# A change to a kernel

A Trainium2 kernel in raw Bass for eight cores. Each change is traced through the code before it is run; then its result is given, and at the end why.

## The inputs

From the reference program:

~~~python
kernel_name = 'mk_hybrid_d1_jaxref_1024_02ed6e'
~~~

The reference program's inputs, by name, type and shape, before any split over the cores:

~~~text
L0_attn_a_x: float32 [16, 2048, 1024]
L0_attn_a_Wq: float32 [1024, 1024]
L0_attn_a_bq: float32 [1024]
L0_attn_a_Wk: float32 [1024, 1024]
L0_attn_a_bk: float32 [1024]
L0_attn_a_Wv: float32 [1024, 1024]
L0_attn_a_bv: float32 [1024]
L0_attn_a_Wo: float32 [1024, 1024]
L0_attn_b_Wq: float32 [1024, 1024]
L0_attn_b_Wk: float32 [1024, 1024]
L0_attn_b_Wv: float32 [1024, 1024]
L0_attn_b_Wo: float32 [1024, 1024]
L0_attn_b_bo: float32 [1024]
L0_ffn_Wp1: float32 [1024, 128]
L0_ffn_bp1: float32 [128]
L0_ffn_Wp2: float32 [128, 8]
L0_ffn_bp2: float32 [8]
L0_ffn_W1: float32 [8, 1024, 2048]
L0_ffn_b1: float32 [8, 2048]
L0_ffn_W2: float32 [8, 2048, 1024]
L0_ffn_b2: float32 [8, 1024]
L0_ffn_Wo: float32 [1024, 1024]
L0_ffn_bo: float32 [1024]
~~~

## The kernel

This version passes the check below. Parts that the changes do not touch are left out, as marked.

~~~python
import numpy as np
from contextlib import ExitStack
import concourse.bass as bass
import concourse.mybir as mybir
from concourse.bass_utils import run_bass_kernel_spmd
from concourse.bass_core_rust import IndirectOffsetOnAxis
F32 = mybir.dt.float32
BF16 = mybir.dt.bfloat16
I32 = mybir.dt.int32
ALU = mybir.AluOpType
AX = mybir.AxisListType
AF = mybir.ActivationFunctionType
B, S, D = 16, 2048, 1024
H, HD = 16, 64
NSEQ = 2
NT = S // 128
NG = S // 512
NCH = D // 128
FF = 2048
NFC = FF // 128
NEXP, NAV = 8, 128
INV_SCALE_A = 1.0 / 32.0
SCALE_B = float(64 ** -0.25)
EPS_LN = 1e-5
EPS_B = 1e-6
TWO_PI_HI = float(np.float32(2 * np.pi))
TWO_PI_LO = float(2 * np.pi - np.float64(np.float32(2 * np.pi)))
KB = 1024
SEMS = (
# ... lines 30 to 99 left out
    def __init__(self):
        self.at = {}
        self.n = {}
        self.known = False
    def again(self):
        self.n = {}
        self.known = True
    def N(self, sem, key=None, by=1):
        self.n[sem] = self.n.get(sem, 0) + by
        if key is not None:
            self.at[sem, key] = self.n[sem]
        return by
    def V(self, sem, key):
        return self.at[sem, key] if self.known else self.at.get((sem, key), 1)
    def last(self, sem):
        return self.n[sem]
def emit(nc, T):
    N, V, last = T.N, T.V, T.last
    es = ExitStack()
    xin = nc.dram_tensor("xin", [NSEQ, S, D], F32, kind="ExternalInput")
    yout = nc.dram_tensor("yout", [NSEQ, S, D], F32, kind="ExternalOutput")
    xs = nc.dram_tensor("xs", [NSEQ, S, D], F32, kind="Internal")
    wks = nc.dram_tensor("wks", [128, NCH, D], BF16, kind="Internal")
# ... lines 123 to 132 left out
    ]:
        dr[name] = nc.dram_tensor(name, shape, F32, kind="ExternalInput")
    sm = {name: es.enter_context(nc.semaphore(name)) for name in SEMS}
    place = [16512]
    def sb(name, shape, dt=F32):
        n = 4 if dt in (F32, I32) else 2
        for k in shape[1:]:
            n *= k
        t = nc.alloc_sbuf_tensor_at(name, shape, dt, offset=place[0])
        place[0] += (n + 31) // 32 * 32
        assert place[0] <= nc.sbuf_usable_end, name
        return t
# ... lines 145 to 161 left out
    def put(off, name, shape, dt=F32):
        place[0] = area + int(off * KB)
        return sb(name, shape, dt)
# ... lines 165 to 168 left out
    w_k = put(80, "a_wk", [128, NCH, D], BF16)
# ... lines 170 to 200 left out
    def layer(n, w1, w2, wo, h, xnT, rs, bo, xn, xt, more):
        f = Layer()
        f.w1 = [put(w1[i], f"w1s{n}{i}", [128, NCH, FF], BF16) for i in range(2)]
        f.w2 = [[put(o[i], f"w2s{n}{s}{i}", [128, 8, D], BF16) for i in range(2)]
                for s, o in enumerate((w2, (w1[0], w1[0] + 16)))]
        f.wo = put(wo, f"wof{n}", [128, NCH, D], BF16)
        f.h = put(h, f"h_sb{n}", [128, NFC, 512], BF16)
# ... lines 208 to 214 left out
    F_ = {1: layer(1, (0, 64), (136, 48), 32, 96, (152, 112), 120, 128, 132, 160, 192),
# ... lines 216 to 235 left out
    R_ = {(1, 0): router_place("a", 180, 184), (1, 1): router_place("f1", 200, 196),
# ... lines 237 to 248 left out
    kmin = sb("kmin", [128, D])
    qn_ = sb("qn_", [128, 2, D], BF16)
    ek = put(176, "ek", [128, D], BF16)
    kp = sb("kp", [128, 2, D], BF16)
    vb = sb("vb", [128, 2, D], BF16)
    qts = sb("qts", [128, 2, NCH, 128], BF16)
    cn = sb("cn", [128, 2, NCH, 128], BF16)
    af = sb("af", [128, 2, NCH, 128], BF16)
    bbo_bc = sb("bbo_bc", [128, D])
    mx16 = sb("mx16", [128, H])
    sm16 = sb("sm16", [128, H])
    kk = sb("kk", [128, 2, NCH])
    rk = sb("rk", [128, 2, NCH])
    def extra(j):
        return (j - 9) // 2 if j in (9, 11, 13, 15) else None
    def b_slot(k):
        return (k + 4) % 6
    wide = [es.enter_context(nc.psum_tensor(f"wide{i}", [128, 2, 512], F32)) for i in range(2)]
    bank = [es.enter_context(nc.psum_tensor(f"bank{i}", [128, 512], F32)) for i in range(4, 8)]
    half = [wide[0][:, 0, :], wide[0][:, 1, :], wide[1][:, 0, :], wide[1][:, 1, :]] + [b[:] for b in bank]
    def flip(i):
        return half[i].bitcast(BF16).rearrange("p (c t) -> p c t", c=NCH)
    def dsrc(n, s):
        return {"a": xin, "f": xs, "b": xs}[PH[n]][s]
    def ddst(n, s):
        return yout[s] if n == len(PH) - 1 else xs[s]
    def rows(ap, t):
        return ap[t * 128:(t + 1) * 128, :]
    PH = ("a", "f", "b", "f")
    def ln_buf(s, t):
        return t % 4 if s == 0 else 1 if t < 8 else 1 + t % 2
    def o_buf(s, t):
        return 0 if t < 12 else ((0, 2, 3, 0), (0, 1, 2, 3))[s][t - 12]
    def ln_sem(s, t):
        return "lnv" if s == 1 and t < 8 else "lna"
    def pool_init(g):
        g.memset(ident[:], 0.0).then_inc(sm["const"], N("const"))
        g.memset(psw[:], 0.0).then_inc(sm["const"], N("const"))
        g.memset(mask2[:], 1.0).then_inc(sm["const"], N("const"))
        g.memset(sels[:], 0.0).then_inc(sm["const"], N("const"))
        g.wait_ge(sm["const"], last("const"))
        g.affine_select(out=ident[:], in_=ident[:], compare_op=ALU.not_equal,
                        fill=1.0, base=0, pattern=[[-1, 128]], channel_multiplier=1)
        p3 = psw[:].rearrange("p (i two) -> p i two", two=2)
        g.affine_select(out=p3[:, :, 0], in_=p3[:, :, 0], compare_op=ALU.not_equal,
                        fill=-1.0, base=-1, pattern=[[-2, 64]], channel_multiplier=1)
        g.affine_select(out=p3[:, :, 1], in_=p3[:, :, 1], compare_op=ALU.not_equal,
                        fill=1.0, base=0, pattern=[[-2, 64]], channel_multiplier=1)
        g.affine_select(out=mask2[:, 0:1], in_=mask2[:, 0:1], compare_op=ALU.is_ge,
                        fill=0.0, base=63, pattern=[[0, 1]], channel_multiplier=-1)
        for b in range(NG):
            s4 = sels[:, b, :].rearrange("p (h i two) -> p h i two", h=2, two=2)
            g.affine_select(out=s4, in_=s4, compare_op=ALU.not_equal, fill=1.0, base=-32 * b,
                            pattern=[[0, 2], [-1, 32], [0, 2]], channel_multiplier=1)
        g.memset(v_sb[:, 6:, :, 64:128], 1.0)
        g.memset(one1[:], 1.0)
        g.memset(mhalf[:], -0.5)
        g.memset(lnk[:], float(-np.log(SCALE_B)))
        g.iota(pos[:], pattern=[[1, 512]], base=0, channel_multiplier=0, allow_small_or_imprecise_dtypes=True)
        g.iota(rev8[:], pattern=[[-1, NEXP]], base=NEXP, channel_multiplier=0,
               allow_small_or_imprecise_dtypes=True)
        ins = g.iota(grid[:], pattern=[[128, NFC]], base=0, channel_multiplier=1,
               allow_small_or_imprecise_dtypes=True)
        ins.then_inc(sm["const"], N("const"))
        for b in range(NG):
            g.wait_ge(sm["const"], last("const"))
            g.memset(poff[32 * b:32 * b + 32, :], float(512 * b)).then_inc(sm["const"], N("const"))
        g.wait_ge(sm["const"], last("const"))
        f3 = frow[:].rearrange("p (b i) -> p b i", b=NG)
        for i in range(32):
            ins = g.memset(f3[:, :, i], float(np.float32(10000.0 ** (-i / 32.0))))
        ins.then_inc(sm["const"], N("const", "all"))
    def place(key):
        return 8 + key[1] if key[0] == 3 and key[1] < 4 else key[-1] % 8
    def pool_rstd(g, key):
        i = place(key)
        g.wait_ge(sm["lns"], V("lns", key))
        g.tensor_scalar(rn[:, i, 0:1], mv[:, i, 1:2], EPS_LN, None, ALU.add).then_inc(sm["lnr"], N("lnr"))
        g.wait_ge(sm["lnr"], last("lnr"))
        g.tensor_tensor(rn[:, i, 0:1], rn[:, i, 0:1], mhalf[:, 0:1], ALU.pow).then_inc(sm["lnr"], N("lnr"))
        g.wait_ge(sm["lnr"], last("lnr"))
        g.tensor_scalar(rn[:, i, 1:2], mv[:, i, 0:1], rn[:, i, 0:1], -1.0, ALU.mult, ALU.mult
                        ).then_inc(sm["lnr"], N("lnr", key))
    def load_w(g, n, nm, dst, src):
        for hf in range(2):
            g.dma_start(dst[:, hf * 4:hf * 4 + 4, :],
                        src.rearrange("(c p) j -> p c j", p=128)[:, hf * 4:hf * 4 + 4, :]
                        ).then_inc(sm[f"{nm}{hf}"], N(f"{nm}{hf}", n, 16))
    def pool_attn_a(g, n):
        load_w(g, n, "wk", w_k, dr["aWkT"])
        load_w(g, n, "wv", w_v, dr["aWvT"])
        load_w(g, n, "wq", w_q, dr["aWqT"])
        load_w(g, n, "wo", w_o, dr["aWoT"])
        for s in range(NSEQ):
# ... lines 343 to 359 left out
            if s == 0:
                g.wait_ge(sm["wks"], V("wks", n))
            g.memset(v_sb[:, 0:6, :, 64:128], 1.0).then_inc(sm["ones"], N("ones", s))
            for c in range(NCH):
# ... lines 364 to 380 left out
    def pool_cos(g, sem, key, c, g_):
        g.wait_ge(sm[sem], V(sem, key))
        prev = before_chunk(key, 2)
        if prev:
            g.wait_ge(sm["rope"], V("rope", prev))
        g.tensor_tensor(rt1[:, c % 2, :], raw[:, c % 2, :], cos_t[:, g_ * 512:(g_ + 1) * 512], ALU.mult
                        ).then_inc(sm["pt1"], N("pt1", key))
    CHUNKS = [(s, k, g_, c) for s in range(NSEQ) for k, g_ in
              [("k", 0), ("k", 1), ("k", 2), ("k", 3), ("q", 0), ("q", 1), ("q", 2), ("q", 3)]
              for c in range(NCH)]
    def before_chunk(key, by):
        i = CHUNKS.index(key) - by
        return CHUNKS[i] if i >= 0 else None
    def gather_w1(g, n, s, cs):
        for c in cs:
            g.indirect_dma_start(F_[n].w1[s][:, c, :], None, dr["fW1"][:],
                                 IndirectOffsetOnAxis(idxw1[:, s, c:c + 1], 0)
                                 ).then_inc(sm[f"g1{c}"], N(f"g1{c}", (n, s), 16))
            if c == NCH - 1:
                g.indirect_dma_start(b1f[:, s, :], None, dr["fb1r"][:], IndirectOffsetOnAxis(idxb[:, s:s + 1], 0)
                                     ).then_inc(sm["gb1"], N("gb1", (n, s), 16))
    def gather_w2(g, n, s, cs):
        for c in cs:
            if c >= 8:
                g.wait_ge(sm[f"g2{c % 8}"], V(f"g2{c % 8}", (n, s, c - 8)))
            g.indirect_dma_start(F_[n].w2[s][c // 8][:, c % 8, :], None, dr["fW2"][:],
                                 IndirectOffsetOnAxis(idxw2[:, s, c:c + 1], 0)
                                 ).then_inc(sm[f"g2{c % 8}"], N(f"g2{c % 8}", (n, s, c), 16))
            if c == NFC - 1:
                g.indirect_dma_start(b2f[:, s, :], None, dr["fb2r"][:], IndirectOffsetOnAxis(idxb[:, s:s + 1], 0)
                                     ).then_inc(sm["gb2"], N("gb2", (n, s), 16))
    def pool_router_ones(g, n, s):
        g.wait_ge(sm["rl3"], V("rl3", (n, s)))
        g.memset(R_[n, s].ones[:], 1.0).then_inc(sm["rpl"], N("rpl", (n, s, "ones")))
    def pool_router(g, n, s):
        r = R_[n, s]
        g.wait_ge(sm["rdv"], V("rdv", (n, s, "var")))
        g.tensor_tensor(r.var[:], r.var[:], mhalf[:, 0:1], ALU.pow).then_inc(sm["rpl"], N("rpl", (n, s, "rstd")))
    def pool_ffn(g, n):
        f = F_[n]
        if n == 1:
            g.wait_ge(sm["pv"], V("pv", (1, NG * NCH * NT - 1)))
            gather_w2(g, n, 0, range(8, NFC))
            g.wait_ge(sm["om"], V("om", (0, 1, NT - 1, 1)))
        g.wait_ge(sm["bo3"], V("bo3", n))
        load_w(g, n, "wo", f.wo, dr["fWo"])
# ... lines 427 to 460 left out
    def pool_attn_b(g, n):
# ... lines 462 to 465 left out
        for j in range(nj):
            if j % NT == 0:
                if j > 0:
                    g.wait_ge(sm["om"], V("om", (n, j - 2, 1)))
                g.memset(af[:, j % 2, :, 0:64], 0.0).then_inc(sm["az"], N("az", (n, j)))
            g.wait_ge(sm["lna"], V("lna", (n, j)))
            if j == 0:
                g.wait_ge(sm["bo"], V("bo", n))
# ... lines 474 to 493 left out
            if 0 <= i < 4:
                gather_w1(g, 3, 0, range(2 * i, 2 * i + 2))
            elif 4 <= i < 8:
                gather_w2(g, 3, 0, range(2 * i - 8, 2 * i - 6))
            elif i == 8:
                g.wait_ge(sm["bq_"], V("bq_", (n, nj - 1, 1)))
                gather_w2(g, 3, 0, range(8, NFC))
    def pool_program(g):
        pool_init(g)
        pool_attn_a(g, 0)
        pool_ffn(g, 1)
        pool_attn_b(g, 2)
        pool_ffn(g, 3)
    stores = [0]
    def load_x(sy, n, key, sem, dst, s, t):
        sy.dma_start(dst, rows(dsrc(n, s), t)).then_inc(sm[sem], N(sem, key, 16))
    def store_x(sy, n, key, src, s, t):
        i = stores[0] % 4
        if stores[0] >= 4:
            sy.wait_ge(sm[f"sd{i}"], last(f"sd{i}"))
        T.at["slot", key] = i
        sy.dma_start(rows(ddst(n, s), t), src).then_inc(sm[f"sd{i}"], N(f"sd{i}", key, 16))
        stores[0] += 1
    def stored(sy, key):
        i = T.at.get(("slot", key), 0)
        sy.wait_ge(sm[f"sd{i}"], V(f"sd{i}", key))
    def all_stored(sy):
        for i in range(4):
            sy.wait_ge(sm[f"sd{i}"], last(f"sd{i}"))
    def load_kv(sy, s, t):
        b = ln_buf(s, t)
        load_x(sy, 0, (0, s, t), f"ld{b}", x_buf[b], s, t)
    def load_o(sy, s, t):
        b = o_buf(s, t)
        load_x(sy, 0, (0, "o", s, t), f"ld{b}", x_buf[b], s, t)
    def store_o(sy, s, t):
        sy.wait_ge(sm["res"], V("res", (0, s, t, 1)))
        store_x(sy, 0, (0, s, t), x_buf[o_buf(s, t)], s, t)
    def load_router(sy, n, s):
        r = R_[n, s]
        sy.dma_start(r.xl[:], xs[s, S - 1:S, :].rearrange("o (c p) -> p (o c)", p=128),
                     allow_slow_non_contiguous=True).then_inc(sm["xl"], N("xl", (n, s), 16))
        sy.dma_start(r.wp1[:], dr["fWp1"].rearrange("(c p) f -> p c f", p=128)
                     ).then_inc(sm["rl0"], N("rl0", (n, s), 16))
        sy.dma_start(r.bp1[:], dr["fbp1"][:]).then_inc(sm["rl1"], N("rl1", (n, s), 16))
        sy.dma_start(r.wp2[:], dr["fWp2"][:]).then_inc(sm["rl2"], N("rl2", (n, s), 16))
        sy.dma_start(r.bp2[:], dr["fbp2"][0:1, :].partition_broadcast(128)
                     ).then_inc(sm["rl3"], N("rl3", (n, s), 16))
    def sp_attn_a(sy, n):
        sy.dma_start(bq_c[:], dr["abq_fm"][:]).then_inc(sm["bq"], N("bq", n, 16))
        sy.dma_start(bk_c[:], dr["abk_fm"][:]).then_inc(sm["bk"], N("bk", n, 16))
        for t in range(NT):
            if t > 3:
                sy.wait_ge(sm["lna"], V("lna", (n, 0, t - 4)))
            load_kv(sy, 0, t)
            if t == 8:
                for hf in range(2):
                    sy.wait_ge(sm[f"wk{hf}"], V(f"wk{hf}", n))
                sy.dma_start(wks[:], w_k[:]).then_inc(sm["wks"], N("wks", n, 16))
        for s in range(NSEQ):
            for t in range(12):
                if t > 0:
                    stored(sy, (0, s, t - 1))
                elif s == 0:
                    sy.wait_ge(sm["lna"], V("lna", (n, 0, 12)))
                load_o(sy, s, t)
                for r in (2 * (t - 8), 2 * (t - 8) + 1):
                    if t >= 8 and s == 0:
                        if r > 0:
                            sy.wait_ge(sm["lnv"], V("lnv", (n, 1, r - 1)))
                        else:
                            sy.wait_ge(sm["lna"], V("lna", (n, 0, 13)))
                        load_kv(sy, 1, r)
                    elif t >= 8 and r < 4:
                        if r > 0:
                            sy.wait_ge(sm["lnv"], V("lnv", (1, r - 1)))
                        load_x(sy, 1, (1, "pre", r), "ldp", x_buf[1], 0, r)
                store_o(sy, s, t)
            if s == 0:
                sy.wait_ge(sm["wks"], V("wks", n))
                sy.wait_ge(sm["pv"], V("pv", (s, NG * NCH * NT - 1)))
                for hf in range(2):
                    sy.dma_start(w_k[:, hf * 4:hf * 4 + 4, :], wks[:, hf * 4:hf * 4 + 4, :]
                                 ).then_inc(sm[f"wr{hf}"], N(f"wr{hf}", n, 16))
                load_o(sy, s, 13)
                load_o(sy, s, 14)
                stored(sy, (0, s, 11))
                load_o(sy, s, 12)
                sy.wait_ge(sm["lnv"], V("lnv", (n, 1, 7)))
                load_kv(sy, 1, 8)
                store_o(sy, s, 12)
                stored(sy, (0, s, 12))
                load_o(sy, s, 15)
                store_o(sy, s, 13)
                stored(sy, (0, s, 13))
                load_kv(sy, 1, 9)
                for t in (14, 15):
                    store_o(sy, s, t)
                all_stored(sy)
                sy.wait_ge(sm["nrm"], V("nrm", (s, NG * NCH - 1)))
                load_router(sy, 1, 0)
                for t in range(10, NT):
                    sy.wait_ge(sm["lna"], V("lna", (n, 1, t - 2)))
                    load_kv(sy, 1, t)
                sy.wait_ge(sm["lna"], V("lna", (n, 1, NT - 2)))
            else:
                stored(sy, (0, s, 11))
                load_o(sy, s, 12)
                sy.wait_ge(sm["lnv"], V("lnv", (1, 3)))
                load_o(sy, s, 13)
                for k in range(4):
                    load_x(sy, 1, (1, k), f"ld{k + 4}", F_[1].xt[:, k, :], 0, k)
                sy.wait_ge(sm["pv"], V("pv", (s, NG * NCH * NT - 1)))
                load_o(sy, s, 14)
                load_o(sy, s, 15)
                for t in range(12, NT):
                    store_o(sy, s, t)
    def f_ld(k):
        return f"ld{(k + 4) % 8}"
    def sp_ffn(sy, n):
        f = F_[n]
        all_stored(sy)
        if n == 1:
            sy.wait_ge(sm["nrm"], V("nrm", (1, NG * NCH - 1)))
        else:
            sy.wait_ge(sm["lna"], V("lna", (2, NSEQ * NT - 1)))
        sy.dma_start(f.bo[:], dr["fbo"][0:1, :].partition_broadcast(128)).then_inc(sm["bo3"], N("bo3", n, 16))
        nk = NSEQ * NT
        for k in range(0 if n == 3 else 4, 8):
            load_x(sy, n, (n, k), f_ld(k), f.xt[:, k % 8, :], k // NT, k % NT)
        load_router(sy, n, 1)
        for k in range(nk):
            sy.wait_ge(sm["res"], V("res", (n, k, 1)))
            store_x(sy, n, (n, k), f.xt[:, k % 8, :], k // NT, k % NT)
            if k + 8 < nk:
                stored(sy, (n, k))
                load_x(sy, n, (n, k + 8), f_ld(k + 8), f.xt[:, k % 8, :], (k + 8) // NT, (k + 8) % NT)
            if k == nk - 5 and n == 1:
# ... lines 632 to 639 left out
    def load_b(sy, n, j):
        load_x(sy, n, (n, j), f"ld{b_slot(j)}", b_xt[:, b_slot(j), :], j // NT, j % NT)
    def sp_attn_b(sy, n):
        nk = NSEQ * NT
        for k in range(nk):
            sy.wait_ge(sm["res"], V("res", (n, k, 1)))
            store_x(sy, n, (n, k), b_xt[:, b_slot(k), :], k // NT, k % NT)
            if k + 6 < nk:
                stored(sy, (n, k))
                load_b(sy, n, k + 6)
            e = extra(k + 3)
            if e is not None:
                if e > 0:
                    sy.wait_ge(sm["lna"], V("lna", (3, e - 1)))
                stored(sy, (n, e))
                load_x(sy, 3, (3, "pre", e), "ldp", b_xe[:], 0, e)
            if k == NT:
                stored(sy, (n, NT - 1))
                load_router(sy, 3, 0)
    def sp_program(sy):
        sp_attn_a(sy, 0)
        sp_ffn(sy, 1)
        sp_attn_b(sy, 2)
        sp_ffn(sy, 3)
        all_stored(sy)
    def pe_flip(t, src, bk, sem, key):
        for c in range(NCH):
            ins = t.transpose(flip(bk)[:, c, :], src[:, c * 128:(c + 1) * 128], ident[:])
        ins.then_inc(sm[sem], N(sem, key))
    def slot_x(s, g_):
        return ring5[(3 * s + g_) % 5]
    def slot_q(s, g_):
        return ring5[(3 * s + 4 + g_) % 5]
    def pe_a_flip(t, n, s, tt):
        t.wait_ge(sm["lna"], V("lna", (n, s, tt)))
        if tt > 1 and ln_sem(s, tt - 2) == "lna":
            t.wait_ge(sm["tra"], V("tra", (n, s, tt - 2)))
        elif s > 0:
            t.wait_ge(sm["res"], V("res", (n, 0, NT - 1, tt % 2)))
            t.wait_ge(sm["trd"], V("trd", (n, s, 7)))
        pe_flip(t, a_xn[:], 6 + tt % 2, "tr", (n, s, tt))
    def pe_early_flip(t, sem_key):
        t.wait_ge(sm["lnv"], V("lnv", sem_key))
        pe_flip(t, a_xn[:], 6, "tr", sem_key)
    def pe_router(t, n, s, step, bk):
        r = R_[n, s]
        if step == 0:
            t.wait_ge(sm["xl"], V("xl", (n, s)))
            t.wait_ge(sm["rpl"], V("rpl", (n, s, "ones")))
            ins = t.matmul(half[bk][:, 0:8], r.ones[:], r.xl[:], start=True, stop=True)
        elif step == 1:
            t.wait_ge(sm["rdv"], V("rdv", (n, s, "sq")))
            ins = t.matmul(half[bk][:, 8:16], r.ones[:], r.xq[:], start=True, stop=True)
        elif step == 2:
            t.wait_ge(sm["rdv"], V("rdv", (n, s, "xl")))
            t.wait_ge(sm["rl0"], V("rl0", (n, s)))
# ... lines 696 to 703 left out
    def pe_chunk(t, n, s, kind, g_, c, w, wname):
        key = (s, kind, g_, c)
        prev = before_chunk(key, 2)
        if prev and prev[1:3] in (("k", 0), ("k", 1), ("k", 2), ("k", 3), ("q", 0)):
            t.wait_ge(sm["kev"], V("kev", prev))
        for cc in range(NCH):
            if c == 0 and cc % 4 == 0:
                t.wait_ge(sm[f"{wname}{cc // 4}"], V(f"{wname}{cc // 4}", n))
            ins = t.matmul(half[c % 2], w[:, cc, c * 128:(c + 1) * 128], slot_x(s, g_)[:, cc, :],
                           start=(cc == 0), stop=(cc == NCH - 1))
        ins.then_inc(sm["kmm"], N("kmm", key))
    def pe_swap(t, s, kind, g_, c):
        key = (s, kind, g_, c)
        t.wait_ge(sm["kev"], V("kev", key))
        prev = before_chunk(key, 2)
        if prev and prev[1:3] in (("k", 0), ("k", 1), ("k", 2), ("k", 3), ("q", 0)):
            t.wait_ge(sm["rope"], V("rope", (prev, "t2")))
        t.matmul(half[2 + c % 2], psw[:], raw[:, c % 2, :], start=True, stop=True
                 ).then_inc(sm["pmm"], N("pmm", key))
    def pe_tables(t):
        t.wait_ge(sm["tab"], V("tab", "cos"))
        t.wait_ge(sm["sin"], V("sin", "sin"))
        for i in range(2 * NG):
            if i > 1:
                t.wait_ge(sm["sin"], V("sin", i - 2))
            t.matmul(half[4 + i % 2], sels[:, i // 2, :], tcs[:, i % 2, :], start=True, stop=True
                     ).then_inc(sm["frq"], N("frq", i))
    def pe_out_mm(t, s, qg, u, cc, bk):
        tl, hf = u // 2, u % 2
        return t.matmul(half[bk], slot_q(s, qg)[:, cc, tl * 128:(tl + 1) * 128],
                        w_o[:, cc, hf * 512:(hf + 1) * 512], start=(cc == 0), stop=(cc == NCH - 1))
    def pe_last_out(t, n, s, u):
        if u == 0:
            t.wait_ge(sm["nrm"], V("nrm", (s, NG * NCH - 1)))
        else:
            uu = (NG - 1) * 8 + u - 2
            t.wait_ge(sm["res"], V("res", (n, s, uu // 2, uu % 2)))
        for cc in range(NCH):
            ins = pe_out_mm(t, s, NG - 1, u, cc, 6 + u % 2)
        ins.then_inc(sm["om"], N("om", (n, s, (NG - 1) * 4 + u // 2, u % 2)))
    def pe_v(t, n, s, i, after):
        g_, tl, hf = i // 8, i // 2 % 4, i % 2
        if after is not None:
            t.wait_ge(sm["vev"], V("vev", (s, after)))
        for cc in range(NCH):
            if s == 0 and i < 2 and cc % 4 == 0:
                t.wait_ge(sm[f"wv{cc // 4}"], V(f"wv{cc // 4}", n))
            ins = t.matmul(half[4 + hf], slot_x(s, g_)[:, cc, tl * 128:(tl + 1) * 128],
                           w_v[:, cc, hf * 512:(hf + 1) * 512], start=(cc == 0), stop=(cc == NCH - 1))
        ins.then_inc(sm["vmm"], N("vmm", (s, i)))
    def v_order(s):
        return list(range(NG * 8)) if s == 0 else [12, 13] + [i for i in range(NG * 8) if i not in (12, 13)]
    def pe_attn_a(t, n, s):
        vo = v_order(s)
        if s == 0:
            for tt in range(4):
                pe_a_flip(t, n, s, tt)
            pe_tables(t)
        else:
            for hh in range(2):
                t.wait_ge(sm["nev"], V("nev", (0, NG * NCH - 1, hh)))
                pe_v(t, n, s, vo[hh], None)
            pe_early_flip(t, (n, 1, 7))
            t.wait_ge(sm["trd"], V("trd", (n, 1, 7)))
            for u in range(8):
                pe_last_out(t, n, 0, u)
        for g_ in range(NG):
            if ln_sem(s, g_ * 4 + 3) == "lna":
                t.wait_ge(sm["tra"], V("tra", (n, s, g_ * 4 + 3)))
            for c in range(NCH):
                pe_chunk(t, n, s, "k", g_, c, w_k, "wr" if s else "wk")
                if (g_, c) != (0, 0):
                    pe_swap(t, *before_chunk((s, "k", g_, c), 1))
# ... lines 777 to 779 left out
                if s == 1 and (g_, c) in ((1, 3), (2, 0), (2, 5), (3, 4)):
                    if g_ == 1:
                        t.wait_ge(sm["vev"], V("vev", (s, 12)))
                    pe_router(t, 1, 0, ((1, 3), (2, 0), (2, 5), (3, 4)).index((g_, c)), 4)
        for j, i in enumerate(vo):
            if s == 1 and j < 2:
                continue
# ... lines 787 to 799 left out
        def place_of(i):
            return i // 128, i // 16 % 8, i % 16
        def scores(i):
            qg, hp, kc = place_of(i)
            if kc == 0 and qg > 0:
                t.wait_ge(sm["rope"], V("rope", (s, "q", qg, hp)))
            for hh in range(2):
                r = slice(hh * 64, hh * 64 + 64)
                ins = t.matmul(wide[i % 2][:, hh, :], k_sb[r, hp, kc * 128:(kc + 1) * 128],
                               slot_q(s, qg)[r, hp, :], start=True, stop=True)
            ins.then_inc(sm["st"], N("st", (s, i)))
        def values(i):
            qg, hp, kc = place_of(i)
            for hh in range(2):
                if kc == 0 and i > 0:
                    t.wait_ge(sm["nev"], V("nev", (s, i // 16 - 1, hh)))
                ins = t.matmul(half[4 + hh], v_sb[:, kc, hp, hh * 64:hh * 64 + 128], e_sb[:, i % 4, hh * 512:(hh + 1) * 512],
                               start=(kc == 0), stop=(kc == NT - 1))
            ins.then_inc(sm["pv"], N("pv", (s, i)))
        def between(i):
# ... lines 820 to 838 left out
            if kc >= 8 and qg > 0:
                cc = kc - 8
                if r == 0:
                    t.wait_ge(sm["nrm"], V("nrm", (s, (qg - 1) * 8 + cc)))
                    if cc == 0:
                        for hf in range(2):
                            t.wait_ge(sm[f"wo{hf}"], V(f"wo{hf}", n))
                if cc == 0 and not (qg == 1 and r == 0):
                    u = (qg - 1) * 8 + r - 1
                    t.wait_ge(sm["res"], V("res", (n, s, u // 2, u % 2)))
                ins = pe_out_mm(t, s, qg - 1, r, cc, 7)
                if kc == 15:
                    ins.then_inc(sm["om"], N("om", (n, s, (qg - 1) * 4 + r // 2, r % 2)))
        n_st = NG * NCH * NT
        scores(0)
# ... lines 854 to 864 left out
    def f_flip(t, n, k):
        t.wait_ge(sm["lna"], V("lna", (n, k)))
        if k > 5:
            t.wait_ge(sm["trd"], V("trd", (n, k - 2)))
        pe_flip(t, F_[n].xn[:, k % 2, :], 6 + k % 2, "tr", (n, k))
# ... lines 870 to 885 left out
    def pe_ffn(t, n, done):
        f = F_[n]
        for G in range(2 * NG):
# ... lines 889 to 893 left out
            for jc in range(NCH):
# ... lines 895 to 904 left out
                if G == 1 and jc % 2 == 0:
                    if jc == 0:
                        t.wait_ge(sm["res"], V("res", (n, 3, 0)))
                    pe_router(t, n, 1, jc // 2, 4)
                flips = (3, 4, 6, 7) if G == 0 else (1, 3, 5, 7)
                if jc in flips and G + 1 < 2 * NG:
                    if G == 0 and jc == 3:
                        t.wait_ge(sm["res"], V("res", (0, 1, NT - 1, 1) if n == 1 else (2, NSEQ * NT - 1, 1)))
                    f_flip(t, n, (G + 1) * 4 + flips.index(jc))
            if G == 2 * NG - 1 and n == 1:
                t.wait_ge(sm["trd"], V("trd", (n, 8 * NG - 2)))
                b_flip(t, 2, 0)
            for u in range(8):
                tl, hf = u // 2, u % 2
                k = G * 4 + tl
                if G > 0 or u > 1:
                    t.wait_ge(sm["res"], V("res", (n, k - 1, hf)))
                if G == 1 and u == 0:
                    t.wait_ge(sm["rdv"], V("rdv", (n, 1, "lg")))
                for jc in range(NCH):
# ... lines 925 to 928 left out
                    ins = t.matmul(half[4 + hf], f.rs[:, jc, tl * 128:(tl + 1) * 128],
                                   f.wo[:, jc, hf * 512:(hf + 1) * 512], start=(jc == 0), stop=(jc == NCH - 1))
                ins.then_inc(sm["om"], N("om", (n, k, hf)))
    def b_flip(t, n, j):
        t.wait_ge(sm["lna"], V("lna", (n, j)))
        if j > 1:
            t.wait_ge(sm["qte"], V("qte", (n, j - 2)))
        pe_flip(t, b_xn[:, j % 2, :], 6 if j == 0 else 5, "tr", (n, j))
    def pe_attn_b(t, n):
        nj = NSEQ * NT
        C = [wide[1][:, 0, :].rearrange("p (c e) -> p c e", c=4), wide[1][:, 1, :].rearrange("p (c e) -> p c e", c=4)]
        att8 = half[4].rearrange("p (c t) -> p c t", c=NCH)
        ks8 = half[4][:, 0:16].rearrange("p (c b) -> p c b", c=NCH)
        def proj(j, w, wname, b0, sem):
            for hf in range(2):
                for cc in range(NCH):
                    if j == 0 and cc % 4 == 0:
                        t.wait_ge(sm[f"{wname}{cc // 4}"], V(f"{wname}{cc // 4}", n))
                    ins = t.matmul(half[b0 + hf], b_xnT[:, j % 2, cc, :], w[:, cc, hf * 512:(hf + 1) * 512],
                                   start=(cc == 0), stop=(cc == NCH - 1))
                ins.then_inc(sm[sem], N(sem, (n, j, hf)))
# ... lines 950 to 980 left out
        for j in range(nj + 1):
# ... lines 982 to 997 left out
            if j < nj:
                if j > 1:
                    t.wait_ge(sm["res"], V("res", (n, j - 2, 1)))
                proj(j, x_k, "wk", 6, "bk_")
            else:
# ... lines 1003 to 1008 left out
            if e is not None:
                t.wait_ge(sm["lna"], V("lna", (3, e)))
                pe_flip(t, b_xne[:], 5, "tr", (3, e))
            if 0 <= step < 4:
# ... lines 1013 to 1024 left out
            if step == 2:
                t.wait_ge(sm["rac"], V("rac", (3, 0)))
            elif 0 <= step < 4:
                t.wait_ge(sm["rdv"], V("rdv", (3, 0, ("sum", "sum2", "", "lg")[step])))
            if j + 1 < nj:
# ... lines 1030 to 1033 left out
            if p >= 0:
# ... lines 1035 to 1039 left out
                for hf in range(2):
                    for c in range(NCH):
                        if p == 0 and c % 4 == 0:
                            t.wait_ge(sm[f"wo{c // 4}"], V(f"wo{c // 4}", n))
                        ins = t.matmul(half[6 + hf], af[:, p % 2, c, :], x_o[:, c, hf * 512:(hf + 1) * 512],
                                       start=(c == 0), stop=(c == NCH - 1))
                    ins.then_inc(sm["om"], N("om", (n, p, hf)))
    def pe_program(t):
        t.wait_ge(sm["const"], V("const", "all"))
        t.matmul(half[0][:, 0:1], frow[:], one1[0:1, :], start=True, stop=True).then_inc(sm["frq"], N("frq", "col"))
        for s in range(NSEQ):
            pe_attn_a(t, 0, s)
        pe_ffn(t, 1, 0)
        pe_attn_b(t, 2)
        pe_ffn(t, 3, 6)
    def dve_tables(v):
        def step(ins, key=None):
            ins.then_inc(sm["tab"], N("tab", key))
            v.wait_ge(sm["tab"], last("tab"))
# ... lines 1059 to 1075 left out
    def dve_stats(v, key, x, ld, ldkey):
        i = place(key)
        v.wait_ge(sm[ld], V(ld, ldkey))
        for h2 in range(2):
            ins = v.bn_stats(st6[:, i % 8, h2, :], x[:, h2 * 512:(h2 + 1) * 512])
        ins.then_inc(sm["lns"], N("lns"))
        v.wait_ge(sm["lns"], last("lns"))
        v.bn_aggr(mv[:, i, :], st6[:, i % 8, :, :]).then_inc(sm["lns"], N("lns", key))
    def dve_early(v, key, prev, ld, ldkey):
        dve_stats(v, key, x_buf[1], ld, ldkey)
        if prev:
            v.wait_ge(sm["tr"], V("tr", prev))
        v.wait_ge(sm["lnr"], V("lnr", key))
        i = place(key)
        v.tensor_scalar(a_xn[:], x_buf[1], rn[:, i, 0:1], rn[:, i, 1:2], ALU.mult, ALU.add
                        ).then_inc(sm["lnv"], N("lnv", key))
    def dve_early_out(v, key, dst):
        v.wait_ge(sm["tr"], V("tr", key))
        v.tensor_copy(dst, flip(6)).then_inc(sm["trd"], N("trd", key))
    def dve_kv_stats(v, s, t):
        b = ln_buf(s, t)
        dve_stats(v, (0, s, t), x_buf[b], f"ld{b}", (0, s, t))
    def dve_rotate(v, key, psem, bk, dst):
        s, kind, g_, c = key
        v.wait_ge(sm[psem], V(psem, key))
        v.tensor_tensor(rt2[:, c % 2, :], half[bk], sin_t[:, g_ * 512:(g_ + 1) * 512], ALU.mult
                        ).then_inc(sm["rope"], N("rope", (key, "t2")))
        v.wait_ge(sm["rope"], last("rope"))
        v.wait_ge(sm["pt1"], V("pt1", key))
        v.tensor_tensor(dst, rt1[:, c % 2, :], rt2[:, c % 2, :], ALU.add).then_inc(sm["rope"], N("rope", key))
    def dve_last_out(v, s, u):
        dve_residual(v, s, (NG - 1) * 8 + u, 6 + u % 2)
    def dve_residual(v, s, u, bk):
        tt, hf = u // 2, u % 2
        b = o_buf(s, tt)
        if hf == 0:
            v.wait_ge(sm[f"ld{b}"], V(f"ld{b}", (0, "o", s, tt)))
        v.wait_ge(sm["om"], V("om", (0, s, tt, hf)))
        x = x_buf[b][:, hf * 512:(hf + 1) * 512]
        v.tensor_tensor(x, x, half[bk], ALU.add).then_inc(sm["res"], N("res", (0, s, tt, hf)))
    def dve_v(v, n, s, i):
        tt, hf = i // 2, i % 2
        v.wait_ge(sm["vmm"], V("vmm", (s, i)))
        v.tensor_tensor(v_sb[:, tt, hf * 4:hf * 4 + 4, :].rearrange("p c (b d) -> p c b d", b=3)[:, :, 0:3:2, :],
                        half[4 + hf].rearrange("p (c b d) -> p c b d", c=4, b=2),
                        bv_bc[:, hf * 512:(hf + 1) * 512].rearrange("p (c b d) -> p c b d", c=4, b=2),
                        ALU.add).then_inc(sm["vev"], N("vev", (s, i)))
    def dve_attn_a(v, n, s):
        vo = v_order(s)
        if s == 0:
            for tt in range(4):
                dve_kv_stats(v, s, tt)
            dve_tables(v)
        else:
            dve_early_out(v, (n, 1, 7), slot_x(1, 1)[:, :, 3 * 128:4 * 128])
            v.wait_ge(sm["bv"], V("bv", (n, s)))
            for i in vo[:2]:
                dve_v(v, n, s, i)
            for u in range(8):
                dve_last_out(v, 0, u)
        for g_ in range(NG):
            sl = slice(g_ * 512, (g_ + 1) * 512)
# ... lines 1138 to 1146 left out
        if s == 0:
            v.wait_ge(sm["bv"], V("bv", (n, s)))
            v.wait_ge(sm["wks"], V("wks", n))
        for i in vo[2 * s:]:
            dve_v(v, n, s, i)
        for c in range(NCH):
            dve_rotate(v, (s, "q", 0, c), "pmm", 2 + c % 2, slot_q(s, 0)[:, c, :])
        def evict(i):
            v.wait_ge(sm["pv"], V("pv", (s, i * 16 + 15)))
            if i > 0:
                v.wait_ge(sm["nrm"], V("nrm", (s, i - 1)))
            for hh in range(2):
                v.tensor_copy(pv_x[:, hh, :], half[4 + hh]).then_inc(sm["nev"], N("nev", (s, i, hh)))
        def normalize(i):
            dst = slot_q(s, i // 8)[:, i % 8, :]
            v.wait_ge(sm["nev"], last("nev"))
            v.tensor_copy(pv_s[0:64, :], pv_x[64:128, 0, :])
            v.tensor_copy(pv_s[64:128, :], pv_x[0:64, 1, :]).then_inc(sm["nrm"], N("nrm"))
            v.wait_ge(sm["nrm"], last("nrm"))
            v.reciprocal(pv_s[:], pv_s[:]).then_inc(sm["nrm"], N("nrm"))
            v.wait_ge(sm["nrm"], last("nrm"))
            for hh in range(2):
                r = slice(hh * 64, hh * 64 + 64)
                ins = v.tensor_tensor(dst[r, :], pv_x[r, hh, :], pv_s[r, :], ALU.mult)
            ins.then_inc(sm["nrm"], N("nrm", (s, i)))
        for i in range(NG * NCH + 1):
            qg, r = i // 8, i % 8
            if i > 0:
                evict(i - 1)
                if (i - 1) // 8 > 0:
                    dve_residual(v, s, i - 1 - 8, 7)
                early = r - 1 if qg == NG - 1 and r > 0 and (s == 0 or r < 5) else None
                if early is not None:
# ... lines 1180 to 1183 left out
            if qg == NG - 1 and s == 0:
                dve_early(v, (n, 1, r), (n, 1, r - 1) if r > 0 else (n, 0, NT - 1), "ld1", (n, 1, r))
            elif qg == NG - 1 and r < 4:
                dve_early(v, (1, r), (1, r - 1) if r > 0 else (n, 1, NT - 1), "ldp", (1, "pre", r))
            if qg + 1 < NG:
# ... lines 1189 to 1197 left out
    def dve_router(v, n, s, part, bk):
        r = R_[n, s]
        def step(ins, key=None):
            ins.then_inc(sm["rdv"], N("rdv", key and (n, s, key)))
            v.wait_ge(sm["rdv"], last("rdv"))
        if part != 2:
            v.wait_ge(sm["rpe"], V("rpe", (n, s, part)))
        if part == 0:
# ... lines 1206 to 1208 left out
            step(v.tensor_mul(r.xq[:], r.xl[:], r.xl[:]), "sq")
        elif part == 1:
            step(v.reduce_sum(r.var[:], half[bk][:, 8:16], axis=AX.X), "sum2")
            step(v.tensor_scalar(r.var[:], r.var[:], 1.0 / D, EPS_LN, ALU.mult, ALU.add), "var")
# ... lines 1213 to 1231 left out
    def dve_ffn(v, n):
        f = F_[n]
        def flip_out(k):
            v.wait_ge(sm["tr"], V("tr", (n, k)))
            v.tensor_copy(f.xnT[k // 4 % 2][:, :, k % 4 * 128:(k % 4 + 1) * 128], flip(6 + k % 2)
                          ).then_inc(sm["trd"], N("trd", (n, k)))
# ... lines 1238 to 1242 left out
        for G in range(2 * NG):
            for tl in range(4):
# ... lines 1245 to 1247 left out
                if G > 0:
                    v.wait_ge(sm["lna"], V("lna", (n, k)))
                else:
                    v.wait_ge(sm[f_ld(k)], V(f_ld(k), (n, k)))
# ... lines 1252 to 1266 left out
            for u in range(8):
                k, hf = G * 4 + u // 2, u % 2
                x = f.xt[:, k % 8, hf * 512:(hf + 1) * 512]
                v.wait_ge(sm["padd"], V("padd", (n, k)))
                v.wait_ge(sm["om"], V("om", (n, k, hf)))
                v.scalar_tensor_tensor(x, half[4 + hf], 0.3, x, ALU.mult, ALU.add
                                       ).then_inc(sm["res"], N("res", (n, k, hf)))
    def dve_attn_b(v, n):
        nj = NSEQ * NT
# ... lines 1276 to 1279 left out
        def residual(j):
            v.wait_ge(sm["padd"], V("padd", (n, j)))
            for hf in range(2):
                x = b_xt[:, b_slot(j), hf * 512:(hf + 1) * 512]
                v.wait_ge(sm["om"], V("om", (n, j, hf)))
                v.tensor_tensor(x, x, half[6 + hf], ALU.add).then_inc(sm["res"], N("res", (n, j, hf)))
        stored(v, (1, nj - 8))
        stored(v, (1, nj - 6))
# ... lines 1288 to 1340 left out
    def dve_program(v):
        for s in range(NSEQ):
            dve_attn_a(v, 0, s)
        dve_ffn(v, 1)
        dve_attn_b(v, 2)
        dve_ffn(v, 3)
    def act_tables(a):
        a.wait_ge(sm["tab"], V("tab", "ang"))
        a.activation(tsh[:], ang[:], AF.Sin, scale=0.5).then_inc(sm["sin"], N("sin", "half"))
        a.activation(tcs[:, 1, :], ang[:], AF.Sin).then_inc(sm["sin"], N("sin", "sin"))
        for i in range(2 * NG):
            b, dst = i // 2, (cos_t, sin_t)[i % 2]
            a.wait_ge(sm["frq"], V("frq", i))
            a.copy(dst[:, b * 512:(b + 1) * 512], half[4 + i % 2]).then_inc(sm["sin"], N("sin", i))
    def act_ln(a, key, x, dst):
        i = place(key)
        a.wait_ge(sm["lnr"], V("lnr", key))
        a.activation(dst, x, AF.Identity, bias=rn[:, i, 1:2], scale=rn[:, i, 0:1]
                     ).then_inc(sm["lna"], N("lna", key))
    def act_router(a, n, s, bk):
        r = R_[n, s]
        a.wait_ge(sm["rpe"], V("rpe", (n, s, 2)))
        a.wait_ge(sm["rl1"], V("rl1", (n, s)))
        a.activation(r.gate[:], half[bk][:, 16:17], AF.Gelu, bias=r.bp1[:]).then_inc(sm["rac"], N("rac", (n, s)))
    def act_attn_a(a, n, s):
        def tile(tt):
            if tt > 0:
                a.wait_ge(sm["tr"], V("tr", (n, s, tt - 1)))
            act_ln(a, (n, s, tt), x_buf[ln_buf(s, tt)], a_xn[:])
        def flip_out(tt):
            a.wait_ge(sm["tr"], V("tr", (n, s, tt)))
            a.copy(slot_x(s, tt // 4)[:, :, tt % 4 * 128:(tt % 4 + 1) * 128], flip(6 + tt % 2)
                   ).then_inc(sm["tra"], N("tra", (n, s, tt)))
        def chunk(kind, g_, c, bias):
            key = (s, kind, g_, c)
            a.wait_ge(sm["kmm"], V("kmm", key))
            prev = before_chunk(key, 2)
            if prev:
                psem = "pmm" if prev[1] == "k" or prev[2] == 0 else "qpm"
                a.wait_ge(sm[psem], V(psem, prev))
                a.wait_ge(sm["pt1"], V("pt1", prev))
            a.activation(raw[:, c % 2, :], half[c % 2], AF.Identity, bias=bias[:, c:c + 1]
                         ).then_inc(sm["kev"], N("kev", key))
# ... lines 1384 to 1411 left out
    def act_hidden(a, n, G, fc):
        s = G // NG
        a.wait_ge(sm["hm"], V("hm", (n, G, fc)))
        a.activation(F_[n].h[:, fc, :], half[fc % 2], AF.Gelu, bias=b1f[:, s, fc:fc + 1]
                     ).then_inc(sm["hev"], N("hev", (n, G, fc)))
    def act_ffn(a, n, done):
        f = F_[n]
        def tile(k):
            if k > 5:
                a.wait_ge(sm["tr"], V("tr", (n, k - 2)))
            act_ln(a, (n, k), f.xt[:, k % 8, :], f.xn[:, k % 2, :])
        for G in range(2 * NG):
# ... lines 1424 to 1434 left out
            if G > 0:
                a.wait_ge(sm["om"], V("om", (n, G * 4 - 1, 1)))
            for jc in range(NCH):
                a.wait_ge(sm["rm"], V("rm", (n, G, jc)))
# ... lines 1439 to 1453 left out
    def act_b_ln(a, n, j):
        if j > 1:
            a.wait_ge(sm["tr"], V("tr", (n, j - 2)))
        act_ln(a, (n, j), b_xt[:, b_slot(j), :], b_xn[:, j % 2, :])
    def act_attn_b(a, n):
        nj = NSEQ * NT
        att8 = half[4].rearrange("p (c t) -> p c t", c=NCH)
        def flip_out(j):
            a.wait_ge(sm["tr"], V("tr", (n, j)))
            if j > 1:
                a.wait_ge(sm["bv_"], V("bv_", (n, j - 2, 1)))
            a.copy(b_xnT[:, j % 2, :, :], flip(6 if j == 0 else 5)).then_inc(sm["tra"], N("tra", (n, j)))
# ... lines 1466 to 1478 left out
        def attention_out(j, b):
            if j % NT * 2 + b == 0:
                return
            a.wait_ge(sm["att"], V("att", (n, j, b)))
            if j > 1:
                a.wait_ge(sm["om"], V("om", (n, j - 2, 1)))
            a.copy(af[:, j % 2, :, b * 64:(b + 1) * 64], att8).then_inc(sm["aev"], N("aev", (n, j, b)))
        flip_out(0)
# ... lines 1487 to 1540 left out
    def act_program(a):
        for s in range(NSEQ):
            act_attn_a(a, 0, s)
        act_ffn(a, 1, 0)
        act_attn_b(a, 2)
        act_ffn(a, 3, 6)
    with nc.Block() as block:
        @block.tensor
        def _(e):
            pe_program(e)
        @block.vector
        def _(e):
            dve_program(e)
        @block.scalar
        def _(e):
            act_program(e)
        @block.gpsimd
        def _(e):
            pool_program(e)
        @block.sync
        def _(e):
            sp_program(e)
    es.close()
    return nc
def build_program():
    table = Table()
    emit(bass.Bass("TRN2", target_bir_lowering=False), table)
    table.again()
    return emit(bass.Bass("TRN2", target_bir_lowering=False), table)
def make_inputs(core, nseq, **w):
    def T(a):
        return np.ascontiguousarray(a.T)
# ... lines 1573 to 1591 left out
def kernel(**inputs):
    inputs = {k: np.asarray(v, dtype=np.float32) for k, v in inputs.items()}
    ncores = 8
    nc = build_program()
    in_maps = [make_inputs(core, NSEQ, **inputs) for core in range(ncores)]
    res = run_bass_kernel_spmd(nc, in_maps, core_ids=list(range(ncores)))
    out = np.empty((B, S, D), dtype=np.float32)
    for core in range(ncores):
        out[core * NSEQ:(core + 1) * NSEQ] = np.asarray(res.results[core]["yout"]).reshape(NSEQ, S, D)
    return out
~~~

## The check

Each version is built for the chip and then run in the instruction-level simulator with its race detector on. The run must end, and the outputs must be finite and agree with the reference within bounds. A version can fail by a data race, a semaphore race, a deadlock, NaN or inf, wrong values, a read of memory that it has not written, or a refusal by the build. The simulator fills memory that was never written with NaN and refuses most reads of bytes that still belong to an earlier tile.

## Change 1, to the kernel above

~~~diff
--- before.py
+++ after.py
@@ -276,9 +276,10 @@
         return ap[t * 128:(t + 1) * 128, :]
     PH = ("a", "f", "b", "f")
     def ln_buf(s, t):
-        return t % 4 if s == 0 else 1 if t < 8 else 1 + t % 2
+        return t % 4 if s == 0 else 1 if t < 8 else (2, 0, 1)[(t - 8) % 3]
     def o_buf(s, t):
-        return 0 if t < 12 else ((0, 2, 3, 0), (0, 1, 2, 3))[s][t - 12]
+        return 0 if t < 12 else ((0, 2, 3, 1), (0, 1, 2, 3))[s][t - 12]
+    LAST = ((13, 14, 12, 15), (12, 13, 14, 15))
     def ln_sem(s, t):
         return "lnv" if s == 1 and t < 8 else "lna"
     def pool_init(g):
@@ -570,30 +571,28 @@
                         load_x(sy, 1, (1, "pre", r), "ldp", x_buf[1], 0, r)
                 store_o(sy, s, t)
             if s == 0:
-                sy.wait_ge(sm["wks"], V("wks", n))
+                sy.wait_ge(sm["lnv"], V("lnv", (n, 1, 7)))
+                load_o(sy, s, 15)
                 sy.wait_ge(sm["pv"], V("pv", (s, NG * NCH * NT - 1)))
-                for hf in range(2):
-                    sy.dma_start(w_k[:, hf * 4:hf * 4 + 4, :], wks[:, hf * 4:hf * 4 + 4, :]
-                                 ).then_inc(sm[f"wr{hf}"], N(f"wr{hf}", n, 16))
                 load_o(sy, s, 13)
                 load_o(sy, s, 14)
                 stored(sy, (0, s, 11))
                 load_o(sy, s, 12)
-                sy.wait_ge(sm["lnv"], V("lnv", (n, 1, 7)))
-                load_kv(sy, 1, 8)
-                store_o(sy, s, 12)
-                stored(sy, (0, s, 12))
-                load_o(sy, s, 15)
-                store_o(sy, s, 13)
-                stored(sy, (0, s, 13))
-                load_kv(sy, 1, 9)
-                for t in (14, 15):
+                sy.wait_ge(sm["wks"], V("wks", n))
+                for hf in range(2):
+                    sy.dma_start(w_k[:, hf * 4:hf * 4 + 4, :], wks[:, hf * 4:hf * 4 + 4, :]
+                                 ).then_inc(sm[f"wr{hf}"], N(f"wr{hf}", n, 16))
+                for i, t in enumerate(LAST[s]):
                     store_o(sy, s, t)
+                    if i in (1, 3):
+                        stored(sy, (0, s, LAST[s][i - 1]))
+                        load_kv(sy, 1, 8 + i // 2)
                 all_stored(sy)
+                load_kv(sy, 1, 10)
                 sy.wait_ge(sm["nrm"], V("nrm", (s, NG * NCH - 1)))
                 load_router(sy, 1, 0)
-                for t in range(10, NT):
-                    sy.wait_ge(sm["lna"], V("lna", (n, 1, t - 2)))
+                for t in range(11, NT):
+                    sy.wait_ge(sm["lna"], V("lna", (n, 1, t - 3)))
                     load_kv(sy, 1, t)
                 sy.wait_ge(sm["lna"], V("lna", (n, 1, NT - 2)))
             else:
@@ -733,14 +732,16 @@
         return t.matmul(half[bk], slot_q(s, qg)[:, cc, tl * 128:(tl + 1) * 128],
                         w_o[:, cc, hf * 512:(hf + 1) * 512], start=(cc == 0), stop=(cc == NCH - 1))
     def pe_last_out(t, n, s, u):
+        tt = LAST[s][u // 2]
         if u == 0:
             t.wait_ge(sm["nrm"], V("nrm", (s, NG * NCH - 1)))
+        elif u == 1:
+            t.wait_ge(sm["res"], V("res", (n, s, (NG - 1) * 4 - 1, 1)))
         else:
-            uu = (NG - 1) * 8 + u - 2
-            t.wait_ge(sm["res"], V("res", (n, s, uu // 2, uu % 2)))
+            t.wait_ge(sm["res"], V("res", (n, s, LAST[s][u // 2 - 1], u % 2)))
         for cc in range(NCH):
-            ins = pe_out_mm(t, s, NG - 1, u, cc, 6 + u % 2)
-        ins.then_inc(sm["om"], N("om", (n, s, (NG - 1) * 4 + u // 2, u % 2)))
+            ins = pe_out_mm(t, s, NG - 1, tt % 4 * 2 + u % 2, cc, 6 + u % 2)
+        ins.then_inc(sm["om"], N("om", (n, s, tt, u % 2)))
     def pe_v(t, n, s, i, after):
         g_, tl, hf = i // 8, i // 2 % 4, i % 2
         if after is not None:
@@ -1104,7 +1105,7 @@
         v.wait_ge(sm["pt1"], V("pt1", key))
         v.tensor_tensor(dst, rt1[:, c % 2, :], rt2[:, c % 2, :], ALU.add).then_inc(sm["rope"], N("rope", key))
     def dve_last_out(v, s, u):
-        dve_residual(v, s, (NG - 1) * 8 + u, 6 + u % 2)
+        dve_residual(v, s, LAST[s][u // 2] * 2 + u % 2, 6 + u % 2)
     def dve_residual(v, s, u, bk):
         tt, hf = u // 2, u % 2
         b = o_buf(s, tt)
~~~

### Trace

1. The diff, hunk by hunk.
   - `ln_buf`: sequence 1 tiles 8..15 rotate over x_buf 2, 0, 1 instead of 1, 2. This also moves their load semaphores, since `load_kv` uses `ld{b}`.
   - `o_buf`: sequence 0 tile 15 moves from x_buf[0] to x_buf[1].
   - New `LAST`: the order of the last four output tiles, (13, 14, 12, 15) for s = 0 and natural order for s = 1.
   - `sp_attn_a`, s == 0 tail: tile 15 is loaded first, `w_k` is reloaded later, stores follow `LAST`, `load_kv` of 8 and 9 is interleaved, 10 goes after `all_stored`, and 11..15 wait three tiles back instead of two.
   - `pe_last_out`: the tile comes from `LAST`, with changed `res` waits, column index and `om` key; banks 6 and 7.
   - `dve_last_out`: the same tile order; banks 6 and 7.

2. Buffer tables by hand. For s = 1, `(2, 0, 1)[(t - 8) % 3]` gives 8→2, 9→0, 10→1, 11→2, 12→0, 13→1, 14→2, 15→0. Tiles 0..7 stay in buffer 1. For s = 0, the late output tiles use 12→0, 13→2, 14→3, 15→1. Tiles 0..11 of `o` use buffer 0 in both sequences.

3. Does loading output tile 15 into x_buf[1] overwrite early tile 7? `load_o(sy, s, 15)` stands behind `sy.wait_ge(sm["lnv"], V("lnv", (n, 1, 7)))`. That `lnv` increment sits on the `tensor_scalar` in `dve_early` that reads `x_buf[1]`. The statistics reads come earlier, through `lns` and `lnr`, which the same routine waits for. The reader is finished.

4. Could that earlier wait deadlock? `store_o(sy, 0, 11)` comes before it and needs `res` (0, 0, 11, 1), which is u = 23. `dve_residual(v, s, i - 1 - 8, 7)` produces that at i = 32. `dve_early` for r = 7 is issued by DVE at i = 31, earlier on the same engine. Its data came from `load_kv(sy, 1, 7)` at t = 11, before `store_o` 11. The wait adds no cycle.

5. The tail for s = 0. Tiles 13 and 14 load into buffers 2 and 3 after the last `pv`, as the old text had it, and 12 into buffer 0 after `stored` 11. The `w_k` reload keeps both of its waits, `wks` and the last `pv`, ahead of it on SP. The loop runs as follows: i = 0 stores 13; i = 1 stores 14, waits `stored` 13 and loads kv 8 into buffer 2; i = 2 stores 12; i = 3 stores 15, waits `stored` 12 and loads kv 9 into buffer 0. Each of those buffers is free because its store has completed. kv 10 into buffer 1 follows `all_stored`, which includes 15. These three are ordered.

6. PE and DVE order in the tail. PE u = 0 writes bank 6, behind the `trd` (n, 1, 7) wait in `pe_attn_a`. u = 1 waits `res` (n, 0, 11, 1), the last DVE read of bank 7. u = 2 waits `res` of tile 13, half 0, which read bank 6; u = 7 waits tile 12, half 1. `pe_out_mm` receives `tt % 4 * 2 + u % 2`: for tile 13, half 0, that is 2, so `tl` = 1 and `hf` = 0, the right columns. `dve_last_out` passes 13·2 = 26 and `dve_residual` recovers tile 13 and the same `om` key. The last pair is still tile 15, so `pe_a_flip`'s wait on `res` (n, 0, NT - 1, ...) still covers both banks. The counts in `om` and `res` follow one common order.

7. The kv loop. t = 11 into buffer 2 waits `lna` 8, which was in buffer 2. t = 12 into buffer 0 waits `lna` 9, in buffer 0. t = 13 into buffer 1 waits `lna` 10; t = 14 into 2 waits 11; t = 15 into 0 waits 12. Period three matches the three-tile wait, so inside the loop each reuse is closed.

8. What follows the loop? The line kept from before is `sy.wait_ge(sm["lna"], V("lna", (n, 1, NT - 2)))`, tile 14. Next comes the outer trip s = 1, t = 0: `if t > 0` is false and `elif s == 0` is false, so no further wait runs. `load_o(sy, 1, 0)` then writes x_buf[0] with `ld0`. In the old table tile 15 was in 1 + 15 % 2 = 2, so buffer 0 was free. In the new table tile 15 is in buffer 0.

9. Is there an order from tile 15's reads to that DMA? ACT reads `x_buf[ln_buf(1, 15)]` = x_buf[0] in `act_ln`, and `tile(15)` first waits `tr` (n, 1, 14). PE issues that flip only after `lna` (n, 1, 14). So the read of tile 15 comes after the very increment that releases SP. From `lna` 14 the branches separate: SP issues the residual load into x_buf[0] at once, while ACT still has to pass `tr` 14 and run the activation. Nothing joins them. `stored` first waits at t = 1, too late.

10. The load of tile 15 itself is also open. SP issues it after `lna` 12 and does not wait for its completion on `ld0`. `lna` 14 depends on tile 14's load, not on 15's. The Trainium skill's DMA page says two DMAs on one queue are not ordered and that the completion semaphore is the ordering available, so the two writes of x_buf[0] are unordered unless a reader's chain happens to help. DVE's statistics call for tile 15 lies partly in left-out lines of `dve_attn_a`, but its place cannot close step 9, because ACT's own read comes after `lna` 14.

11. A side effect: both DMAs increment `ld0`, so DVE's wait for (0, 1, 15) could be met partly by the second DMA's increments. That possible semaphore fault depends on DVE's unseen position. A wrong value is likewise possible if the load lands early. The unordered pair on x_buf[0] does not depend on either.

12. Weighing. The reordered tail, the banks and the three-deep rotation close. The wait on tile `NT - 2` after the loop does not protect buffer 0, which now holds tile 15 when sequence 1's first residual tile is loaded. That pair is unordered on every schedule, so the forecast is a data race on x_buf[0] between SP's load and ACT's read of tile 15 (and the load of tile 15), with a semaphore race on `ld0` as the lesser candidate.

Verdict before the run: it fails with a data race (chance of passing: 4 in 100).

### Result

The version failed with a data race.

~~~text
RaceCondition: Single-core race (core 0)
WRITE(a_xt_80) without proper synchronization with prior op WRITE(a_xt_80) that updates ld0 to 320, but this WRITE only waited on ld0 >= 304. Both are SDMA packets (numbered per (queue, engine) ring, over the whole run, in the order their producers registered them): prior is packets on HWDGE queue of SP (qSPDynamicHW) engines 0,1,2,3,4,5,6,7,8,9,10,11,12,13,14,15 (#73 on engine 0); current is packets on HWDGE queue of SP (qSPDynamicHW) engines 0,1,2,3,4,5,6,7,8,9,10,11,12,13,14,15 (#74 on engine 0): same ring (engine 0), but no packet from #73 up to (not including) #74 carries DMB or WB, and a [cut]
Prior Instruction I-31844 :  SP DMACopy out=[dt.float32@a_xt_80_set:[[2048, 128], [1, 1024]]] in=[dt.float32@xin_set+4063232:[[1024, 128], [1, 1024]]] queue=qSPDynamicHW mode=Copy oob_is_err=True cce_op=AluOpType.bypass single_packet=False ant_dge_precooked=True  update:S[ld0]+=16
Current Instruction I-31846 :  SP DMACopy out=[dt.float32@a_xt_80_set:[[2048, 128], [1, 1024]]] in=[dt.float32@xin_set+2097152:[[1024, 128], [1, 1024]]] queue=qSPDynamicHW mode=Copy oob_is_err=True cce_op=AluOpType.bypass single_packet=False ant_dge_precooked=True  update:S[ld0]+=16
~~~

## Trying a fix

Steps 8 and 10 found this. The prior write to a_xt_80 is load_kv(sy, 1, 15), whose completion brings ld0 to 320; the current write is load_o(sy, 1, 0). Only 304, tile 12's load, is ordered. Waiting for lna of tile NT - 1 covers load, statistics and activation.

~~~diff
--- before.py
+++ after.py
@@ -595,5 +595,5 @@
                     sy.wait_ge(sm["lna"], V("lna", (n, 1, t - 3)))
                     load_kv(sy, 1, t)
-                sy.wait_ge(sm["lna"], V("lna", (n, 1, NT - 2)))
+                sy.wait_ge(sm["lna"], V("lna", (n, 1, NT - 1)))
             else:
                 stored(sy, (0, s, 11))
~~~

Tile 15's activation follows its statistics, and those wait for its ld0 count, so SP rewrites x_buf[0] only after that load and both readers. No count or address changes. A cycle would need tile 15's normalisation to depend on a later SP load; nothing printed does, since its data, w_k and the router loads are issued earlier. Left-out lines and a fault hidden later in the run remain the risk. Chance of passing: 90 in 100.

The patched version passed the check.

The pass confirms that waiting for `lna` of tile 15 orders the reported pair in the simulator; the patched version was not run on a chip. The patch cures the fault. It gives up the overlap of `load_o(sy, 1, 0)` with tile 15's normalization and keeps the whole change. "No count or address changes" holds for increments; the awaited `lna` count does rise. That no later SP load is needed first was argued from printed lines only.

## Why change 1 failed

The deciding rule is the Trainium skill's DMA page: two DMAs on one queue are not ordered, and the ordering comes from a wait on the completion semaphore, made by the issuing engine or reaching it through a chain of waits, as `lna` of tile 15 does in the patch. Before the change, tile 15 of sequence 1 sat in buffer 1 + 15 % 2 = 2, and `all_stored(sy)` had freed buffer 0, so the `NT - 2` wait was enough. By that rule a chip could go wrong too, and ACT could also normalize overwritten data.

The trace in hindsight. Step 10 reached the pair that the message names, and step 8 found the stale `NT - 2` wait. Step 12 puts ACT's read of tile 15 first; that race is real by the printed `tile` code, but the message names the write pair instead. Step 11's doubt over `ld0` rested partly on left-out lines of `dve_attn_a`, and no run shows it separately. The patched version does not have it, because `lna` 15 comes only after tile 15's load has been counted on `ld0`, and the next `ld0` load is issued after that. The pass also agrees with the closings of steps 3 to 7, in the simulator.

To carry over. When a change alters a buffer rotation, recompute which tile is the last in each buffer, and check that the next load into that buffer is ordered after that tile's load and after its last read, also across the end of the loop.
